# A change to a kernel

A Trainium2 kernel in Tile. Each change is traced through the code before it is run; then its result is given, and at the end why.

## The kernel

This version passes the check below. Parts that the changes do not touch are left out, as marked.

~~~python
from contextlib import ExitStack
import concourse.bass as bass
import concourse.tile as tile
from concourse import bass_isa, mybir
from concourse.masks import make_identity
from concourse._compat import with_exitstack
F32 = mybir.dt.float32
BF16 = mybir.dt.bfloat16
AF = mybir.ActivationFunctionType
ALU = mybir.AluOpType
AX = mybir.AxisListType
PSUM = bass.MemoryType.PSUM
DRAM = bass.MemoryType.DRAM
C = 128
HW = 28
T = HW * HW
HT = T // 2
MAGIC = 12582912.0
BN_EPS = 1e-5
VEC = dict(
    gamma1=1, beta1=1, gamma2=1, beta2=1,
    att_gamma=1, bq=1, bk=1,
# ... lines 23 to 31 left out
def columns(widths):
    at, out = 0, {}
    for name, w in widths.items():
        out[name] = (at, at + w)
        at += w
    return out, at
VEC_AT, NVEC = columns(VEC)
PK3_AT, NPK3 = columns(PK3)
PK4_AT, NPK4 = columns(PK4)
TOK_AT = columns(PK4 | PK4_TOK)[0]
def halves(ap):
    return ap.rearrange("p (h x) -> p h x", h=2)
@with_exitstack
def tile_kernel(ctx: ExitStack, tc: tile.TileContext, x, w1t, w2t, m2t, vecs, pk3, pk4, out):
    nc = tc.nc
    NB = x.shape[0]
    cpool = ctx.enter_context(tc.tile_pool(name="cpool", bufs=1))
    dram = ctx.enter_context(tc.tile_pool(name="dram", bufs=1, space=DRAM))
    vec = cpool.tile([C, NVEC], F32, name="vec")
    nc.sync.dma_start(vec, vecs)
    def v(name, i=0, p=C):
        a = VEC_AT[name][0] + i
        return vec[:p, a : a + 1]
    ident = cpool.tile([C, C], F32, name="ident")
    make_identity(nc, ident)
    eps = cpool.tile([C, 1], F32, name="eps")
    nc.vector.memset(eps, BN_EPS)
    x2d = [dram.tile([C, T], F32, name=f"x2d{b}") for b in range(NB)]
    utd = [dram.tile([C, 2, T], F32, name=f"utd{b}") for b in range(NB)]
    ztd = [dram.tile([C, 2, T], F32, name=f"ztd{b}") for b in range(NB)]
    c2d, s2, b2x15 = conv_block(tc, cpool, dram, x, w1t, w2t, m2t, v, eps)
    tables = Tables(tc)
# ... lines 64 to 66 left out
def bn_affine(nc, pool, stats, gamma, beta, unit, eps, name):
    mv = pool.tile([C, 2], F32, name=f"mv{name}")
    nc.vector.bn_aggr(mv, stats.rearrange("p n s -> p (n s)"))
    std = pool.tile([C, 1], F32, name=f"std{name}")
    nc.scalar.activation(std, mv[:, 1:2], AF.Sqrt, bias=eps, scale=unit * unit)
    rstd = pool.tile([C, 1], F32, name=f"rstd{name}")
    nc.vector.reciprocal(rstd, std)
    s = pool.tile([C, 1], F32, name=f"s{name}")
    nc.vector.tensor_scalar(s, rstd, gamma, unit, ALU.mult, ALU.mult)
    ms = pool.tile([C, 1], F32, name=f"ms{name}")
    nc.vector.tensor_mul(ms, mv[:, 0:1], s)
    b15 = pool.tile([C, 1], F32, name=f"b15{name}")
# ... lines 79 to 85 left out
        acc = ps[:, half, :HT].rearrange("p (h w) -> p h w", w=HW)
# ... lines 87 to 97 left out
def conv_block(tc, cpool, dram, x, w1t, w2t, m2t, v, eps):
    nc = tc.nc
    NB = x.shape[0]
    GRP = 2
    c1d = [dram.tile([C, GRP, T], F32, name=f"c1d{b}") for b in range(NB // GRP)]
    c2d = [dram.tile([C, T], F32, name=f"c2d{b}") for b in range(NB)]
    with ExitStack() as ctx:
        wp = ctx.enter_context(tc.tile_pool(name="wq", bufs=1))
        big = ctx.enter_context(tc.tile_pool(name="cv", bufs=3))
        ps = ctx.enter_context(tc.tile_pool(name="cvps", bufs=4, space=PSUM))
        def quantised(name, src, mask, dtype):
            w = wp.tile([C, 9 * C], F32, name="w", tag="wtmp", bufs=2)
            nc.sync.dma_start(w, src)
            if mask is not None:
                m = wp.tile([C, 9 * C], F32, name="m", tag="wtmp2")
                nc.sync.dma_start(m, mask)
                nc.vector.scalar_tensor_tensor(w, m, 0.5, w, ALU.is_gt, ALU.mult)
            t = wp.tile([C, 9 * C], F32, name="t", tag="wtmp3", bufs=2)
            nc.scalar.activation(t, w, AF.Tanh)
            mx = wp.tile([C, 1], F32, name=f"mx{name}")
            nc.vector.tensor_reduce(mx, t, AX.X, ALU.max, apply_absolute_value=True)
            mxa = wp.tile([C, 1], F32, name=f"mxa{name}")
            nc.gpsimd.partition_all_reduce(mxa, mx, C, bass_isa.ReduceOp.max)
            r = wp.tile([C, 1], F32, name=f"r{name}")
# ... lines 122 to 126 left out
            q = wp.tile([C, 9, C], dtype, name=f"q{name}")
# ... lines 128 to 131 left out
        st1 = wp.tile([C, NB * 2, 6], F32, name="st1")
        for g in range(NB // GRP):
            xt = big.tile([C, GRP, T], F32, name="xt")
            nc.sync.dma_start(xt, x[g * GRP : (g + 1) * GRP].rearrange("b c t -> c b t"))
            raw = big.tile([C, GRP, T], F32, name="raw")
            for k in range(GRP):
                acc = ps.tile([C, 2, 512], F32, name="acc")
# ... lines 139 to 144 left out
        s1x15 = wp.tile([C, 1], F32, name="s1x15")
        nc.vector.tensor_scalar(s1x15, s1, 15.0, None, ALU.mult)
        st2 = wp.tile([C, NB * 2, 6], F32, name="st2")
        for g in range(NB // GRP):
            ld = big.tile([C, GRP, T], F32, name="xt")
            nc.sync.dma_start(ld, c1d[g])
            act = big.tile([C, GRP, T], F32, name="act")
            nc.scalar.activation(act, ld, AF.Relu, bias=b1x15, scale=s1x15)
            nc.vector.tensor_scalar(act, act, 15.0, MAGIC, ALU.min, ALU.add)
            qa = big.tile([C, GRP, T], BF16, name="qa")
            nc.vector.tensor_scalar(qa, act, MAGIC, None, ALU.subtract)
            for k in range(GRP):
                acc = ps.tile([C, 2, 512], F32, name="acc")
                conv3x3(nc, acc, q2, qa[:, k, :])
                raw = big.tile([C, T], F32, name="raw2")
# ... lines 160 to 162 left out
                nc.sync.dma_start(c2d[g * GRP + k], raw)
        s2, b2x15 = bn_affine(nc, cpool, st2, v("gamma2"), v("beta2"), 1.0 / 225.0, eps, "2")
    return c2d, s2, b2x15
class Tables:
    def __init__(self, tc):
        self.tc, self.load, self.since = tc, None, []
    def behind(self, ins, others):
        for o in others:
            self.tc.add_manual_dep(
                ins.ins, o.ins.name,
                mybir.DependencyInfo(mybir.DependencyClass.NoSync, mybir.DependencyReason.DATA), reason="table",
            )
    def act(self, *args, **kw):
        ins = self.tc.nc.scalar.activation(*args, **kw)
        if args[2] in (AF.Exp, AF.Ln, AF.Silu):
            if self.load is not None:
                self.behind(ins, [self.load])
            self.since.append(ins)
    def use(self, name):
        ins = self.tc.nc.scalar.preload_act_table_set(name)
        self.behind(ins, self.since or ([] if self.load is None else [self.load]))
        self.load, self.since = ins, []
EXP_LN = "natural_log_exp_and_others"
SILU = "silu_and_others"
def attention_and_mamba(tc, tables, x, c2d, s2, b2x15, x2d, utd, ztd, pk3, pk4, vec, v, ident, eps):
    nc = tc.nc
    act = tables.act
    NB = x.shape[0]
    NT, TP = 7, 112
    NQ, NG = 5, 6
    QT, ET = T // 4, T // 8
    HW2 = HT + ET
    dram = tc.tile_pool(name="dram3", bufs=2, space=DRAM)
    with ExitStack() as ctx:
        dram = ctx.enter_context(dram)
        x1d = [dram.tile([C, T], F32, name=f"x1d{i}", bufs=1) for i in range(4)]
        wp = ctx.enter_context(tc.tile_pool(name="w3", bufs=1))
        pk = wp.tile([C, NPK3], F32, name="pk")
        nc.sync.dma_start(pk, pk3[:, :NPK3])
        def w(name, a=0, b=None, p=C):
            lo, hi = PK3_AT[name]
            return pk[:p, lo + a : (hi if b is None else lo + b)]
        mean_w = wp.tile([C, C], F32, name="mean_w")
        nc.vector.memset(mean_w, 1.0 / C)
        wxc = wp.tile([C, 256], F32, name="wxc")
        wz = wp.tile([C, 256], F32, name="wz")
        nc.sync.dma_start(wz, pk4[:, TOK_AT["Wz"][0] : TOK_AT["Wz"][1]])
        taps = wp.tile([C, 4, 160], F32, name="taps")
        winz = wp.tile([C, 160], F32, name="winz")
        bias = wp.tile([C, 2, 5], F32, name="bias")
        with tc.tile_pool(name="w3t", bufs=1) as tp, tc.tile_pool(name="w3p", bufs=1, space=PSUM) as pp:
            tmp2 = tp.tile([C, 256], F32, name="tmp2")
            nc.sync.dma_start(wxc, pk4[:, TOK_AT["P1"][0] : TOK_AT["P1"][1]])
            nc.sync.dma_start(tmp2, pk4[:, TOK_AT["P2"][0] : TOK_AT["P2"][1]])
            nc.vector.tensor_mul(wxc, wxc, tmp2)
            once = tp.tile([C, 960], F32, name="once")
            nc.sync.dma_start(once, pk3[:, NPK3:])
            cwr = once[:, :640].rearrange("p (k d) -> p k d", k=4)
            win = once[:, 640:]
            nc.vector.tensor_scalar(winz, win[:, 160:], v("norm_w"), None, ALU.mult)
            winx = tp.tile([C, 160], F32, name="winx")
            nc.vector.tensor_scalar(winx, win[:, :160], v("norm_w"), None, ALU.mult)
            nc.vector.tensor_tensor(taps, cwr, winx.unsqueeze(1).broadcast_to([C, 4, 160]), ALU.mult)
            inb_ps = pp.tile([C, 512], F32, name="inb_ps")
            inb = tp.tile([C, 4], F32, name="inb")
            for i, at in enumerate((0, 160)):
                nc.tensor.matmul(
                    inb_ps[:, i : i + 1], lhsT=win[:, at : at + C], rhs=v("norm_b"), start=True, stop=True
                )
                nc.vector.tensor_copy(inb[:, i : i + 1], inb_ps[:, i : i + 1])
            for i, at in enumerate((128, 288)):
                for j in range(4):
                    nc.tensor.matmul(
                        inb_ps[32 * j : 32 * j + 32, 2 + i : 3 + i], lhsT=win[:, at : at + 32], rhs=v("norm_b"),
                        start=True, stop=True,
                    )
                nc.vector.tensor_copy(inb[:, 2 + i : 3 + i], inb_ps[:, 2 + i : 3 + i])
            sums = tp.tile([C, 2, 4], F32, name="sums")
            for i, part in enumerate("AB"):
                nc.vector.tensor_copy(sums[:, i, 0:1], v(f"cw{part}", 0))
                for k in range(1, 4):
                    nc.vector.tensor_add(sums[:, i, k : k + 1], sums[:, i, k - 1 : k], v(f"cw{part}", k))
                nc.vector.tensor_scalar(sums[:, i], sums[:, i], inb[:, 2 * i : 2 * i + 1], None, ALU.mult)
                nc.vector.tensor_add(bias[:, i, 0:1], sums[:, i, 3:4], v(f"cb{part}"))
                nc.vector.tensor_copy(bias[:, i, 1:2], inb[:, 2 * i + 1 : 2 * i + 2])
                for t in range(3):
                    nc.vector.tensor_scalar(
                        bias[:, i, 2 + t : 3 + t], sums[:, i, 2 - t : 3 - t], -1.0, None, ALU.mult
                    )
        p2 = ctx.enter_context(tc.tile_pool(name="p3", bufs=2))
        p1 = ctx.enter_context(tc.tile_pool(name="p3b", bufs=1))
        st = ctx.enter_context(tc.tile_pool(name="st3", bufs=3))
        pss = ctx.enter_context(tc.tile_pool(name="pss3", bufs=1, space=PSUM))
        psb = ctx.enter_context(tc.tile_pool(name="psb3", bufs=2, space=PSUM))
        psh = ctx.enter_context(tc.tile_pool(name="psh3", bufs=1, space=PSUM))
        psy = ctx.enter_context(tc.tile_pool(name="psy3", bufs=1, space=PSUM))
        def wide_psum():
            return pss.tile([C, 2, 512], F32, name="wide")
        def bank():
            return psb.tile([C, 512], F32, name="bank")
        def product(dst, terms):
            for i, (lhsT, rhs) in enumerate(terms):
                nc.tensor.matmul(dst, lhsT=lhsT, rhs=rhs, start=(i == 0), stop=(i == len(terms) - 1))
        def quarters(dst, terms, first=True):
            for i, (lhsT, rhs) in enumerate(terms):
                for j in range(4):
                    nc.tensor.matmul(
                        dst[32 * j : 32 * j + 32], lhsT=lhsT, rhs=rhs[:, j * QT : (j + 1) * QT],
                        start=(first and i == 0), stop=(i == len(terms) - 1), skip_group_check=True,
                    )
        def product_q(dst, h, lhsT, lhsT4, ab):
            nc.tensor.matmul(dst, lhsT=lhsT, rhs=ab[:, h, :HT], start=True, stop=False)
            for k in range(2):
                nc.tensor.matmul(
                    dst[:, k * QT : (k + 1) * QT], lhsT=lhsT4(2 * h + k), rhs=ab[:, :, HT:], start=False, stop=(k == 1)
                )
        def eighths(m):
            return m.rearrange("p (h x) -> p h x", h=2)
        A = wp.tile([C, NG * NQ], F32, name="A")
        a0 = VEC_AT["Alog"][0]
        act(A, vec[:, a0 : a0 + NG * NQ], AF.Exp)
        nc.vector.tensor_scalar(A, A, -1.0, None, ALU.mult)
        fold = wp.tile([C, 32], F32, name="fold")
        for r in range(4):
            nc.vector.tensor_copy(fold[32 * r : 32 * r + 32, :], ident[32 * r : 32 * r + 32, 32 * r : 32 * r + 32])
        def tmp(name, n=T):
            return p2.tile([C, n], F32, name=name, tag="tmp", bufs=9)
        def both(name):
            return p2.tile([C, 2, HW2], F32, name=name, tag="both", bufs=3)
        HALF = [slice(h * HT, (h + 1) * HT) for h in range(2)]
        def attention(b):
            raw = tmp("raw")
            nc.sync.dma_start(raw, c2d[b])
            idn = tmp("idn")
            nc.sync.dma_start(idn, x[b])
            nc.vector.scalar_tensor_tensor(raw, raw, s2, idn, ALU.mult, ALU.add)
            act(raw, raw, AF.Relu, bias=b2x15, scale=15.0)
            nc.vector.tensor_scalar(raw, raw, 15.0, MAGIC, ALU.min, ALU.add)
            x0 = p1.tile([C, T], F32, name="x0")
            nc.vector.tensor_scalar(x0, raw, MAGIC, 1.0 / 15.0, ALU.subtract, ALU.mult)
            acc = wide_psum()
            for h in range(2):
                product(acc[:48, h, :HT], [(w("WqkT"), x0[:, HALF[h]])])
            qt = p1.tile([16, T], F32, name="qt")
            kt = p1.tile([16, T], F32, name="kt")
            act(halves(qt), acc[0:16, :, :HT], AF.Identity, bias=v("bq", p=16))
            k0 = VEC_AT["bk"][0]
            act(halves(kt), acc[32:48, :, :HT], AF.Identity, bias=vec[32:48, k0 : k0 + 1])
            yield
            vt_ps = wide_psum()[:TP]
            for j in range(NT):
                nc.tensor.matmul(
                    vt_ps[:, j // 4, (j % 4) * C : (j % 4 + 1) * C],
                    lhsT=x0[:, j * TP : (j + 1) * TP], rhs=w("WvT"), start=True, stop=True,
                )
            vt = p1.tile([TP, NT, C], F32, name="vt")
            for h, n in ((0, 4), (1, 3)):
                nc.vector.tensor_tensor(
                    vt[:, 4 * h : 4 * h + n, :],
                    vt_ps[:, h, : n * C].rearrange("p (j c) -> p j c", c=C),
                    w("bv", p=TP).unsqueeze(1).broadcast_to([TP, n, C]),
                    ALU.add,
                )
            yield
            x1 = p2.tile([C, T], F32, name="x1", bufs=3)
            rows = {}
            def transposed(i, h, n):
                e, rden, et = rows[i]
                tr = bank()[:TP]
                for j in range(n):
                    nc.tensor.matmul(
                        tr[:, j * TP : (j + 1) * TP], lhsT=e[:, (4 * h + j) * TP : (4 * h + j + 1) * TP],
                        rhs=ident[:TP, :TP], is_transpose=True,
                        start=(j == 0), stop=(j == n - 1), skip_group_check=True,
                    )
                act(et[:, 4 * h : 4 * h + n, :], tr[:, : n * TP].rearrange("p (j c) -> p j c", c=TP), AF.Copy)
            for i in range(NT + 1):
                if i < NT:
                    sc = wide_psum()[:TP]
                    for h in range(2):
                        product(sc[:, h, :HT], [(qt[:, i * TP : (i + 1) * TP], kt[:, HALF[h]])])
                    nmax = p2.tile([TP, 1], F32, name="nmax")
                    nc.vector.tensor_reduce(nmax, sc[:, :, :HT], AX.XY, ALU.max, negate=True)
                if i > 0:
                    transposed(i - 1, 0, 4)
                yield
                if i < NT:
                    e = p2.tile([TP, T], F32, name="e")
                    den = p2.tile([TP, 1], F32, name="den")
                    act(halves(e), sc[:, :, :HT], AF.Exp, bias=nmax, accum_out=den)
                    rden = p2.tile([TP, 1], F32, name="rden")
                    nc.vector.reciprocal(rden, den)
                    rows[i] = e, rden, p1.tile([TP, NT, TP], F32, name="et")
                if i > 0:
                    transposed(i - 1, 1, 3)
                yield
                if i > 0:
                    _, rden, et = rows.pop(i - 1)
                    av = bank()
                    for j in range(NT):
                        nc.tensor.matmul(
                            av[:TP, :C], lhsT=et[:, j, :], rhs=vt[:, j, :], start=(j == 0), stop=(j == NT - 1)
                        )
                    avn = p2.tile([TP, C], F32, name="avn")
                    act(avn, av[:TP, :C], AF.Copy, scale=rden)
                    nc.tensor.matmul(
                        av[:, C : C + TP], lhsT=avn, rhs=ident[:TP, :TP], is_transpose=True,
                        start=True, stop=True, skip_group_check=True,
                    )
                    cols = slice((i - 1) * TP, i * TP)
                    nc.vector.scalar_tensor_tensor(
                        x1[:, cols], av[:, C : C + TP], v("att_gamma"), x0[:, cols], ALU.mult, ALU.add
                    )
                    yield
            nc.sync.dma_start(x1d[b % 4], x1)
            return x1
        ready = []
        def silus(extra=()):
            tables.use(SILU)
            for m in extra:
                act(m, m, AF.Silu)
            for tok, dst in ready:
                act(tok, tok, AF.Silu)
                nc.sync.dma_start(dst, tok)
            ready.clear()
            tables.use(EXP_LN)
        def inputs(x1):
            s = tmp("s")
            swapped = x1.rearrange("p (h w) -> p w h", w=HW)
            s_wh = s.rearrange("p (w h) -> p w h", h=HW)
            act(s[0:32], x1[0:32], AF.Copy)
            act(s[32:64], x1[32:64, ::-1], AF.Copy)
            act(s_wh[64:96], swapped[64:96], AF.Copy)
            act(s_wh[96:128], swapped[96:128, ::-1, ::-1], AF.Copy)
            for h in range(2):
                acc = bank()[:, :HT]
                product(acc, [(mean_w, s[:, HALF[h]])])
                nc.vector.tensor_sub(s[:, HALF[h]], s[:, HALF[h]], acc)
            yield
            sq = tmp("sq")
            act(sq, s, AF.Square)
            for h in range(2):
                acc = bank()[:, :HT]
                product(acc, [(mean_w, sq[:, HALF[h]])])
                act(sq[:, HALF[h]], acc, AF.Ln, bias=eps)
            act(sq, sq, AF.Exp, scale=-0.5)
            yield
            xn = tmp("xn", T + 3)
            nc.gpsimd.memset(xn[:, 0:3], 0.0)
            nc.gpsimd.tensor_tensor(xn[:, 3:], s, sq, ALU.mult)
            yield
            shifted = [xn[:, k : k + T] for k in range(4)]
            u = p2.tile([C, 2, HW2], F32, name="u")
            z = p2.tile([C, 2, HW2], F32, name="z")
            acc = bank()
            quarters(acc[:, :QT], [(taps[:, k, C:], shifted[k]) for k in range(4)])
            quarters(acc[:, QT : 2 * QT], [(winz[:, C:], shifted[3])], first=False)
            act(u[:, :, HT:], eighths(acc[:, :QT]), AF.Identity, bias=bias[:, 1, 0:1])
            act(z[:, :, HT:], eighths(acc[:, QT : 2 * QT]), AF.Identity, bias=bias[:, 1, 1:2])
            nc.gpsimd.tensor_tensor(u[:32, 0, HT : HT + 3], u[:32, 0, HT : HT + 3], bias[:32, 1, 2:5], ALU.add)
            yield
            for h in range(2):
                acc = bank()[:, :HT]
                product(acc, [(taps[:, k, :C], shifted[k][:, HALF[h]]) for k in range(4)])
                act(u[:, h, :HT], acc, AF.Identity, bias=bias[:, 0, 0:1])
                yield
            nc.gpsimd.tensor_tensor(u[:, 0, 0:3], u[:, 0, 0:3], bias[:, 0, 2:5], ALU.add)
            for h in range(2):
                acc = bank()[:, :HT]
                product(acc, [(winz[:, :C], shifted[3][:, HALF[h]])])
                act(z[:, h, :HT], acc, AF.Identity, bias=bias[:, 0, 1:2])
            yield
            silus((u, z))
            yield
            dbc = p1.tile([56, T], F32, name="dbc")
            for h in range(2):
                acc = bank()[:56, :HT]
                product_q(acc, h, w("WxA"), lambda j: w("WxB", j * 56, (j + 1) * 56), u)
                act(dbc[:, HALF[h]], acc, AF.Copy)
            bcd = dram.tile([48, T], F32, name="bcd")
            nc.sync.dma_start(bcd, dbc[8:56])
            dt = dbc[:8]
            yield
            ab, pos = both("ab"), both("pos")
            for h in range(2):
                acc = bank()[:, :HT]
                product(acc, [(w("WdtT", 0, C, 8), dt[:, HALF[h]])])
                act(ab[:, h, :HT], acc, AF.Abs, bias=v("bdtA"))
                act(pos[:, h, :HT], acc, AF.Relu, bias=v("bdtA"))
            acc = bank()[:, :QT]
            quarters(acc, [(w("WdtT", C, 160, 8), dt)])
            act(ab[:, :, HT:], eighths(acc), AF.Abs, bias=v("bdtB"))
            act(pos[:, :, HT:], eighths(acc), AF.Relu, bias=v("bdtB"))
            yield
            act(ab, ab, AF.Exp, scale=-1.0)
            w1 = both("w1")
# ... lines 459 to 465 left out
            dud = dram.tile([2, 160, T], F32, name="dud")
            for m, src in enumerate((pos, ab)):
                nc.sync.dma_start(halves(dud[m, :C]), src[:, :, :HT])
                for j in range(4):
# ... lines 470 to 473 left out
        def rows_bc(b, g):
            bcd = given[b][2]
            for k, name in enumerate("BC"):
                t = p2.tile([C, T], F32, name=f"{name}r", bufs=2)
                n = 24 * k + 4 * g
                nc.sync.dma_start(t, bcd[n : n + 4, :].unsqueeze(1).broadcast_to([4, 32, T]))
                rows_of[name, b, g] = t
        def rows_d(b, q, k):
            name = ("dr", "ur")[k]
            t = p2.tile([C, T], F32, name=name, bufs=NQ)
            nc.sync.dma_start(t, given[b][3][k, 32 * q : 32 * q + 32, :].unsqueeze(0).broadcast_to([4, 32, T]))
            rows_of[name, b, q] = t
        def after(b, ys):
            z = given.pop(b)[1]
            x1 = tmp("x1r")
            nc.sync.dma_start(x1, x1d[b % 4])
            nc.gpsimd.tensor_tensor(ys, ys, z, ALU.mult)
            r = p1.tile([C, T], F32, name="r")
            r_hw = r.rearrange("p (h w) -> p w h", w=HW)
            back = r[:, ::-1]
            back_hw = r_hw[:, ::-1, ::-1]
            for h in range(2):
                acc = bank()[:, :HT]
                product_q(acc, h, w("WoutA"), lambda j: w("WoutB", j * C, (j + 1) * C), ys)
                half = acc.rearrange("p (w h) -> p w h", h=HW)
                act(r[0:32, HALF[h]], acc[0:32], AF.Copy)
                act(back[32:64, HALF[h]], acc[32:64], AF.Copy)
                act(r_hw[64:96, h * 14 : (h + 1) * 14], half[64:96], AF.Copy)
                act(back_hw[96:128, h * 14 : (h + 1) * 14], half[96:128], AF.Copy)
                yield
            x2 = p1.tile([C, T], F32, name="x2")
            for h in range(2):
                acc = bank()[:, :HT]
                product(acc, [(w("fwT"), r[:, HALF[h]])])
                nc.vector.scalar_tensor_tensor(x2[:, HALF[h]], acc, v("scale"), x1[:, HALF[h]], ALU.mult, ALU.add)
            nc.sync.dma_start(x2d[b], x2)
            yield
            for dst, weight, bt in ((utd, wxc, "cbT"), (ztd, wz, None)):
                for dh in range(2):
                    tok = tmp("tok")
                    for h in range(2):
                        acc = bank()[:, :HT]
                        product(acc, [(weight[:, dh * C : (dh + 1) * C], x2[:, HALF[h]])])
                        act(tok[:, HALF[h]], acc, AF.Identity, **(dict(bias=v(bt, dh)) if bt else {}))
                    ready.append((tok, dst[b][:, dh, :]))
                yield
        x1s, given, rows_of, decays, hs, cs, yps = {}, {}, {}, {}, {}, {}, {}
        idle = iter(())
        def at(n):
            b, n = divmod(n, NG * NQ)
            return (b,) + divmod(n, NQ)
        def on_gpsimd(g, q):
            return q == 1 or (q == 3 and g % 2 == 1)
        def in_psum(g, q):
            return q == 2 or (q == 4 and on_gpsimd(g, 3))
        def attend(b):
            x1s[b] = yield from attention(b)
        def prepare(b):
            given[b] = yield from inputs(x1s.pop(b))
        def inject(n):
            b, g, q = at(n)
            if n == 0:
                rows_bc(0, 0)
                for i in range(NQ):
                    for k in range(2):
                        rows_d(0, i, k)
            h = hs[n] = st.tile([C, T], F32, name="h", bufs=10)
            nc.gpsimd.tensor_tensor(h, rows_of["ur", b, q], rows_of["B", b, g], ALU.mult)
            if q == 0:
                nxt = (b, g + 1) if g + 1 < NG else (b + 1, 0)
                if nxt[0] < NB:
                    rows_bc(*nxt)
            if g == NG - 1 and b + 1 < NB:
                rows_d(b + 1, q, 1)
        def decay(n):
            b, g, q = at(n)
            if in_psum(g, q):
                a = psh.tile([C, 1024], F32, name="ah")[:, :T]
            else:
                a = st.tile([C, T], F32, name="a", bufs=4)
            k = g * NQ + q
            act(a, rows_of["dr", b, q], AF.Exp, scale=A[:, k : k + 1])
            decays[n] = a
            if g == NG - 1 and b + 1 < NB:
                rows_d(b + 1, q, 0)
        def scan(n):
            b, g, q = at(n)
            a, h = decays.pop(n), hs[n]
            if in_psum(g, q):
                state = a
            elif on_gpsimd(g, q):
                state = h
            else:
                state = psh.tile([C, 1024], F32, name="ah")[:, :T]
            nc.vector.tensor_tensor_scan(state, a, h, 0.0, ALU.mult, ALU.add)
            (nc.gpsimd if on_gpsimd(g, q) else nc.vector).tensor_tensor(h, state, rows_of["C", b, g], ALU.mult)
        def sums(n):
            b, g, q = at(n)
            if q == 3:
                if g == 0:
                    yps[b] = psy.tile([C, 2, 512], F32, name="y")
                for hf in range(2):
                    for i in range(4):
                        nc.tensor.matmul(
                            yps[b][32 * i : 32 * i + 32, hf, :HT], lhsT=fold, rhs=hs[n - 3 + i][:, HALF[hf]],
                            start=(g == 0), stop=False, skip_group_check=True,
                        )
                for i in range(4):
                    del hs[n - 3 + i]
            elif q == 4:
                h = hs.pop(n)
                for hf in range(2):
                    for j in range(4):
                        lo = j * QT + hf * ET
                        nc.tensor.matmul(
                            yps[b][32 * j : 32 * j + 32, hf, HT:HW2], lhsT=fold, rhs=h[:, lo : lo + ET],
                            start=False, stop=(g == NG - 1), skip_group_check=True,
                        )
        def result(b):
            u, y = given[b][0], yps.pop(b)
            yo = p1.tile([C, 2, HW2], F32, name="yo")
            nc.vector.scalar_tensor_tensor(yo[:, :, :HT], u[:, :, :HT], v("DA"), y[:, :, :HT], ALU.mult, ALU.add)
            nc.vector.scalar_tensor_tensor(yo[:, :, HT:], u[:, :, HT:], v("DB"), y[:, :, HT:HW2], ALU.mult, ALU.add)
            return yo
        for b in range(2):
            for _ in attend(b):
                pass
        for _ in prepare(0):
            pass
        AHEAD, NU = 5, NG * NQ
        total = NB * NU
        sides = [idle] * 3
        for n in range(-AHEAD, total):
            if n >= 0 and n % NU == 0:
                b = n // NU
                sides = [
                    after(b - 1, result(b - 1)) if b > 0 else idle,
                    prepare(b + 1) if b + 1 < NB else idle,
                    attend(b + 2) if b + 2 < NB else idle,
                ]
            if n + AHEAD < total:
                inject(n + AHEAD)
            if 0 <= n + 3 < total and not in_psum(*at(n + 3)[1:]):
                decay(n + 3)
            if n >= 0:
                scan(n)
            if 0 <= n + 2 < total and in_psum(*at(n + 2)[1:]):
                decay(n + 2)
            if n >= 0:
                sums(n)
                for steps in sides:
                    next(steps, None)
                if n % NU == NU - 1:
                    for steps in sides:
                        for _ in steps:
                            pass
        for _ in after(NB - 1, result(NB - 1)):
            pass
        silus()
def token_mamba(tc, tables, x2d, utd, ztd, pk4, v, ident, eps, out, NB):
    nc = tc.nc
    NPIX = NB * T
    G = 14
    NGRP = NPIX // (G * C)
    PX = G * C
    NS, ND, NK, DB = 16, 16, 8, 4
    NBLK = ND // DB
    F = DB * NS * G
    DG = DB * G
    chunks = [(g, min(4, G - g)) for g in range(0, G, 4)]
    dram = tc.tile_pool(name="dram4", bufs=1, space=DRAM)
    with ExitStack() as ctx:
        dram = ctx.enter_context(dram)
        wp = ctx.enter_context(tc.tile_pool(name="w4", bufs=1))
        A = wp.tile([C, 512], F32, name="A")
        pk = wp.tile([C, NPK4], F32, name="pk")
        nc.sync.dma_start(pk, pk4[:, :NPK4])
        ap = ctx.enter_context(tc.tile_pool(name="a4", bufs=2))
        p2 = ctx.enter_context(tc.tile_pool(name="p4", bufs=2))
        p1 = ctx.enter_context(tc.tile_pool(name="p4b", bufs=1))
        db = ctx.enter_context(tc.tile_pool(name="db4", bufs=5))
        cp = ctx.enter_context(tc.tile_pool(name="c4", bufs=4))
        xrp = ctx.enter_context(tc.tile_pool(name="xr4", bufs=4))
        ps = ctx.enter_context(tc.tile_pool(name="ps4", bufs=3, space=PSUM))
        psd = ctx.enter_context(tc.tile_pool(name="psd4", bufs=1, space=PSUM))
        psh = ctx.enter_context(tc.tile_pool(name="psh4", bufs=1, space=PSUM))
        psy = ctx.enter_context(tc.tile_pool(name="psy4", bufs=2, space=PSUM))
        def w(name, a=0, b=None):
            lo, hi = PK4_AT[name]
            return pk[:, lo + a : (hi if b is None else lo + b)]
        grp = wp.tile([C, C], F32, name="grp")
# ... lines 665 to 667 left out
        ygd = [dram.tile([C, PX], F32, name=f"ygd{i}") for i in range(2)]
# ... lines 669 to 671 left out
        def bank():
            return ps.tile([C, 512], F32, name="bank")
        xr = {}
        def finish_image(b):
            xo = xr.pop(b)
            stats = p2.tile([C, 2, 6], F32, name="stats")
            for h in range(2):
                nc.vector.bn_stats(stats[:, h, :], xo[:, h * HT : (h + 1) * HT])
            mv = p2.tile([C, 2], F32, name="mv")
# ... lines 681 to 683 left out
            sm = p2.tile([C, 8], F32, name="sm", bufs=4)
# ... lines 685 to 696 left out
            res = p1.tile([C, T], F32, name="res")
            nc.sync.dma_start(res, x2d[b])
            e = p1.tile([C, T], F32, name="gate")
# ... lines 700 to 707 left out
        def load_rows(src, k, dh, g, n):
            lo, hi = k * PX + g * C, k * PX + (g + n) * C
            t = cp.tile([C, 512], F32, name="rows", bufs=6)
            for b in range(lo // T, (hi - 1) // T + 1):
                p, q = max(lo, b * T), min(hi, (b + 1) * T)
                nc.sync.dma_start(t[:, p - lo : q - lo], src[b][:, dh, p - b * T : q - b * T])
            return t
        group = {}
        def x_proj(k):
            BC = p2.tile([C, NK, 2 * NS, G], F32, name="BC")
            BCf = BC.rearrange("p t j g -> p (t j) g")
            acc = psd.tile([C, 512], F32, name="dt")
# ... lines 720 to 741 left out
            small = p2.tile([C, 2, NK, G], F32, name="small")
            nc.vector.tensor_copy(small[:, 0].rearrange("p t g -> p (t g)"), acc[:, : NK * G])
            prod = p1.tile([C, NK, NS, G], F32, name="w1")
# ... lines 745 to 754 left out
        def of_tg(m):
            return m.unsqueeze(2).broadcast_to([C, NK, ND, G])
        def delta_u(k, dh):
            small = group[k][1]
            delta = p2.tile([C, NK, ND, G], F32, name="delta")
# ... lines 760 to 762 left out
            u = p2.tile([C, NK, ND, G], F32, name="u")
# ... lines 764 to 777 left out
            e = p1.tile([C, NK, ND, G], F32, name="e")
# ... lines 779 to 781 left out
            w1 = p1.tile([C, NK, ND, G], F32, name="w1")
# ... lines 783 to 791 left out
            diag = p1.tile([C, NK, ND, G], F32, name="diag")
            nc.vector.tensor_tensor(diag, u, of_tg(small[:, 1]), ALU.mult)
            half[k, dh] = delta, u, diag
        def exps(k, dh, i):
            delta = half[k, dh][0]
            a = ap.tile([C, NK - 1, DB, NS, G], F32, name="a")
            for d in range(DB):
                for n in range(NS):
                    col = (dh * ND + i * DB + d) * NS + n
                    act(a[:, :, d, n, :], delta[:, 1:, i * DB + d, :], AF.Exp, scale=A[:, col : col + 1])
            return a
        def block(k, dh, i, a, ysb):
            BC = group[k][0]
# ... lines 805 to 808 left out
            def B(t):
                return BC[:, t, :NS, :].rearrange("p n g -> p (n g)").unsqueeze(1).broadcast_to([C, DB, NS * G])
            def Cc(t):
                return BC[:, t, NS:, :].rearrange("p n g -> p (n g)").unsqueeze(1).broadcast_to([C, DB, NS * G])
            def of_dg(m):
                return m.unsqueeze(2).broadcast_to([C, DB, NS, G])
            def inject(t):
                x = db.tile([C, DB, NS, G], F32, name="db")
                nc.gpsimd.tensor_tensor(
                    x, of_dg(du[:, t, ds, :]), BC[:, t, :NS, :].unsqueeze(1).broadcast_to([C, DB, NS, G]), ALU.mult
                )
                return x
            at = lambda t: a[:, t - 1]
            h = psh.tile([C, 1024], F32, name="h")[:, :F]
            h_d = h.rearrange("p (d x) -> p d x", d=DB)
            late = p1.tile([C, 2, DB, NS, G], F32, name="late")
# ... lines 825 to 834 left out
            y = psy.tile([C, 512], F32, name="y")[:, : NK * DG]
# ... lines 836 to 842 left out
        def gate(k, dh, ysb):
            yf = ysb.rearrange("p t d g -> p (t d) g")
            for g, n in chunks:
# ... lines 846 to 853 left out
                yg = cp.tile([C, 512], F32, name="yg", bufs=3)
# ... lines 855 to 858 left out
                else:
                    yg0 = cp.tile([C, 512], F32, name="yg", bufs=3)
# ... lines 861 to 868 left out
                    while at < lo + m:
                        b, o = divmod(at, T)
                        c = min(lo + m - at, T - o)
                        if b not in xr:
                            xr[b] = xrp.tile([C, T], F32, name="xr")
# ... lines 874 to 876 left out
            if dh == 1:
                for b in sorted(xr):
                    if (b + 1) * T <= (k + 1) * PX:
                        yield from finish_image(b)
                        yield
        def take(steps, n):
            for _ in range(n):
                next(steps, None)
        halves_ = [(k, dh) for k in range(NGRP) for dh in range(2)]
        for _ in x_proj(0):
            pass
        for _ in delta_u(0, 0):
            pass
        a = exps(0, 0, 0)
        ends = iter(())
        for q, (k, dh) in enumerate(halves_):
            following = halves_[q + 1] if q + 1 < len(halves_) else None
            ysb = p1.tile([C, NK, ND, G], F32, name="ysb")
# ... lines 895 to 912 left out
        for _ in ends:
            pass
def pack(np, widths, parts):
    cols = []
    for name, width in widths.items():
        a = np.asarray(parts[name])
        a = a.reshape(a.shape[0], -1)
        assert a.shape[1] == width, name
        if a.shape[0] < C:
            a = np.concatenate([a, np.zeros((C - a.shape[0], width), np.float32)], 0)
        cols.append(a)
    return np.ascontiguousarray(np.concatenate(cols, 1))
def host_layout(np, i):
# ... lines 926 to 929 left out
    tail = lambda a: np.tile(a[C:], (4,) + (1,) * (a.ndim - 1))
# ... lines 931 to 933 left out
    vecs = dict(
        gamma1=f("L0_conv_gamma1"), beta1=f("L0_conv_beta1"), gamma2=f("L0_conv_gamma2"), beta2=f("L0_conv_beta2"),
        att_gamma=np.tile(f("L1_conv_gamma"), C), bq=f("L1_conv_bq"), bk=np.concatenate([np.zeros(32, np.float32), f("L1_conv_bk")]),
# ... lines 937 to 939 left out
        scale=np.tile(L2("scale"), C),
        Alog=alog.reshape(5, 32, 6, 4).transpose(3, 1, 2, 0).reshape(C, 30),
        cbT=np.tile(L3("conv_b").reshape(2, 16), 8).T, DT=np.tile(L3("D").reshape(2, 16), 8).T,
        gn_gamma=L3("gn_gamma"), gn_beta=L3("gn_beta"),
    )
    def by_quarter(a):
        out = np.zeros((4, 32, 4, a.shape[1]), np.float32)
        for j in range(4):
            out[j, :, j] = a
        return out.reshape(C, -1)
    W_x, W_out = L2("W_x").T, L2("W_out").T
    p3 = dict(
        WqkT=np.concatenate([f("L1_conv_Wq").T, np.zeros((C, 16), np.float32), f("L1_conv_Wk").T], 1), WvT=f("L1_conv_Wv").T, bv=full(f("L1_conv_bv")),
        WxA=W_x[:C], WxB=by_quarter(W_x[C:]), WdtT=L2("W_dt").T,
        WoutA=W_out[:C], WoutB=by_quarter(W_out[C:]), fwT=L2("fusion_w").T,
    )
# ... lines 956 to 984 left out
def kernel(**inputs):
# ... lines 986 to 990 left out
    given, args = {}, []
    for name, a in arrays.items():
        given[f"in_{name}"] = a
        args.append(nc.dram_tensor(f"in_{name}", a.shape, mybir.dt.from_np(a.dtype), kind="ExternalInput").ap())
    NB = arrays["x"].shape[0]
    out = nc.dram_tensor("out", (NB, C, T), F32, kind="ExternalOutput").ap()
# ... lines 997 to 1001 left out
~~~

## The check

Each version is built for the chip and then run in the instruction-level simulator with its race detector on. The run must end, and the outputs must be finite and agree with the reference within bounds. A version can fail by a data race, a semaphore race, a deadlock, NaN or inf, wrong values, a read of memory that it has not written, or a refusal by the build. The simulator fills memory that was never written with NaN and refuses most reads of bytes that still belong to an earlier tile. Tile gives a tile its slot at its first write; tiles of one tag take their slots in the order in which the code first writes them, while other ready work may be reordered; a deadlock over slots is found when the kernel is built.

## Change 1, to the kernel above

~~~diff
--- before.py
+++ after.py
@@ -178,9 +178,10 @@
             if self.load is not None:
                 self.behind(ins, [self.load])
             self.since.append(ins)
-    def use(self, name):
+        return ins
+    def use(self, name, after=()):
         ins = self.tc.nc.scalar.preload_act_table_set(name)
-        self.behind(ins, self.since or ([] if self.load is None else [self.load]))
+        self.behind(ins, (self.since or ([] if self.load is None else [self.load])) + list(after))
         self.load, self.since = ins, []
 EXP_LN = "natural_log_exp_and_others"
 SILU = "silu_and_others"
@@ -210,6 +211,8 @@
         taps = wp.tile([C, 4, 160], F32, name="taps")
         winz = wp.tile([C, 160], F32, name="winz")
         bias = wp.tile([C, 2, 5], F32, name="bias")
+        fixA = wp.tile([3, C], F32, name="fixA")
+        fixB = wp.tile([3, 32], F32, name="fixB")
         with tc.tile_pool(name="w3t", bufs=1) as tp, tc.tile_pool(name="w3p", bufs=1, space=PSUM) as pp:
             tmp2 = tp.tile([C, 256], F32, name="tmp2")
             nc.sync.dma_start(wxc, pk4[:, TOK_AT["P1"][0] : TOK_AT["P1"][1]])
@@ -249,6 +252,12 @@
                     nc.vector.tensor_scalar(
                         bias[:, i, 2 + t : 3 + t], sums[:, i, 2 - t : 3 - t], -1.0, None, ALU.mult
                     )
+            for i, (fix, n) in enumerate(((fixA, C), (fixB, 32))):
+                rows_ps = pp.tile([C, 512], F32, name=f"rows_ps{i}")
+                nc.tensor.matmul(
+                    rows_ps[:3, :n], lhsT=bias[:n, i, 2:5], rhs=ident[:n, :n], start=True, stop=True
+                )
+                nc.vector.tensor_copy(fix, rows_ps[:3, :n])
         p2 = ctx.enter_context(tc.tile_pool(name="p3", bufs=2))
         p1 = ctx.enter_context(tc.tile_pool(name="p3b", bufs=1))
         st = ctx.enter_context(tc.tile_pool(name="st3", bufs=3))
@@ -285,8 +294,15 @@
         fold = wp.tile([C, 32], F32, name="fold")
         for r in range(4):
             nc.vector.tensor_copy(fold[32 * r : 32 * r + 32, :], ident[32 * r : 32 * r + 32, 32 * r : 32 * r + 32])
-        def tmp(name, n=T):
-            return p2.tile([C, n], F32, name=name, tag="tmp", bufs=9)
+        DA = wp.tile([C, C], F32, name="DA")
+        DB = wp.tile([C, C], F32, name="DB")
+        nc.vector.tensor_scalar(DA, ident, v("DA"), None, ALU.mult)
+        nc.vector.tensor_scalar(DB, ident, v("DB"), None, ALU.mult)
+        xn = wp.tile([C, T + 3], F32, name="xn")
+        nc.vector.memset(xn[:, 0:3], 0.0)
+        shifted = [xn[:, k : k + T] for k in range(4)]
+        def tmp(name):
+            return p2.tile([C, T], F32, name=name, tag="tmp", bufs=8)
         def both(name):
             return p2.tile([C, 2, HW2], F32, name=name, tag="both", bufs=3)
         HALF = [slice(h * HT, (h + 1) * HT) for h in range(2)]
@@ -324,7 +340,7 @@
                     ALU.add,
                 )
             yield
-            x1 = p2.tile([C, T], F32, name="x1", bufs=3)
+            x1 = p2.tile([C, T], F32, name="x1")
             rows = {}
             def transposed(i, h, n):
                 e, rden, et = rows[i]
@@ -377,8 +393,8 @@
             nc.sync.dma_start(x1d[b % 4], x1)
             return x1
         ready = []
-        def silus(extra=()):
-            tables.use(SILU)
+        def silus(extra=(), after=()):
+            tables.use(SILU, after)
             for m in extra:
                 act(m, m, AF.Silu)
             for tok, dst in ready:
@@ -407,32 +423,34 @@
                 act(sq[:, HALF[h]], acc, AF.Ln, bias=eps)
             act(sq, sq, AF.Exp, scale=-0.5)
             yield
-            xn = tmp("xn", T + 3)
-            nc.gpsimd.memset(xn[:, 0:3], 0.0)
             nc.gpsimd.tensor_tensor(xn[:, 3:], s, sq, ALU.mult)
             yield
-            shifted = [xn[:, k : k + T] for k in range(4)]
             u = p2.tile([C, 2, HW2], F32, name="u")
-            z = p2.tile([C, 2, HW2], F32, name="z")
+            z = p2.tile([C, 2, HW2], F32, name="z", bufs=3)
             acc = bank()
             quarters(acc[:, :QT], [(taps[:, k, C:], shifted[k]) for k in range(4)])
+            nc.tensor.matmul(
+                acc[:32, 0:3], lhsT=fixB, rhs=ident[:3, :3], start=False, stop=True, skip_group_check=True
+            )
             quarters(acc[:, QT : 2 * QT], [(winz[:, C:], shifted[3])], first=False)
             act(u[:, :, HT:], eighths(acc[:, :QT]), AF.Identity, bias=bias[:, 1, 0:1])
             act(z[:, :, HT:], eighths(acc[:, QT : 2 * QT]), AF.Identity, bias=bias[:, 1, 1:2])
-            nc.gpsimd.tensor_tensor(u[:32, 0, HT : HT + 3], u[:32, 0, HT : HT + 3], bias[:32, 1, 2:5], ALU.add)
             yield
             for h in range(2):
                 acc = bank()[:, :HT]
                 product(acc, [(taps[:, k, :C], shifted[k][:, HALF[h]]) for k in range(4)])
+                if h == 0:
+                    nc.tensor.matmul(
+                        acc[:, 0:3], lhsT=fixA, rhs=ident[:3, :3], start=False, stop=True, skip_group_check=True
+                    )
                 act(u[:, h, :HT], acc, AF.Identity, bias=bias[:, 0, 0:1])
                 yield
-            nc.gpsimd.tensor_tensor(u[:, 0, 0:3], u[:, 0, 0:3], bias[:, 0, 2:5], ALU.add)
             for h in range(2):
                 acc = bank()[:, :HT]
                 product(acc, [(winz[:, :C], shifted[3][:, HALF[h]])])
-                act(z[:, h, :HT], acc, AF.Identity, bias=bias[:, 0, 1:2])
-            yield
-            silus((u, z))
+                last = act(z[:, h, :HT], acc, AF.Identity, bias=bias[:, 0, 1:2])
+            yield
+            silus((u, z), [last])
             yield
             dbc = p1.tile([56, T], F32, name="dbc")
             for h in range(2):
@@ -487,14 +505,15 @@
             z = given.pop(b)[1]
             x1 = tmp("x1r")
             nc.sync.dma_start(x1, x1d[b % 4])
-            nc.gpsimd.tensor_tensor(ys, ys, z, ALU.mult)
+            yo = p1.tile([C, 2, HW2], F32, name="yo")
+            nc.vector.tensor_tensor(yo, ys[:, :, :HW2], z, ALU.mult)
             r = p1.tile([C, T], F32, name="r")
             r_hw = r.rearrange("p (h w) -> p w h", w=HW)
             back = r[:, ::-1]
             back_hw = r_hw[:, ::-1, ::-1]
             for h in range(2):
                 acc = bank()[:, :HT]
-                product_q(acc, h, w("WoutA"), lambda j: w("WoutB", j * C, (j + 1) * C), ys)
+                product_q(acc, h, w("WoutA"), lambda j: w("WoutB", j * C, (j + 1) * C), yo)
                 half = acc.rearrange("p (w h) -> p w h", h=HW)
                 act(r[0:32, HALF[h]], acc[0:32], AF.Copy)
                 act(back[32:64, HALF[h]], acc[32:64], AF.Copy)
@@ -518,7 +537,6 @@
                     ready.append((tok, dst[b][:, dh, :]))
                 yield
         x1s, given, rows_of, decays, hs, cs, yps = {}, {}, {}, {}, {}, {}, {}
-        idle = iter(())
         def at(n):
             b, n = divmod(n, NG * NQ)
             return (b,) + divmod(n, NQ)
@@ -529,6 +547,8 @@
         def attend(b):
             x1s[b] = yield from attention(b)
         def prepare(b):
+            while b not in x1s:
+                yield
             given[b] = yield from inputs(x1s.pop(b))
         def inject(n):
             b, g, q = at(n)
@@ -550,7 +570,7 @@
             if in_psum(g, q):
                 a = psh.tile([C, 1024], F32, name="ah")[:, :T]
             else:
-                a = st.tile([C, T], F32, name="a", bufs=4)
+                a = st.tile([C, T], F32, name="a", bufs=5)
             k = g * NQ + q
             act(a, rows_of["dr", b, q], AF.Exp, scale=A[:, k : k + 1])
             decays[n] = a
@@ -572,11 +592,18 @@
             if q == 3:
                 if g == 0:
                     yps[b] = psy.tile([C, 2, 512], F32, name="y")
+                    u = given[b][0]
+                    for hf in range(2):
+                        for D, cols in ((DA, slice(0, HT)), (DB, slice(HT, HW2))):
+                            nc.tensor.matmul(
+                                yps[b][:, hf, cols], lhsT=D, rhs=u[:, hf, cols], start=(D is DA), stop=False,
+                                skip_group_check=True,
+                            )
                 for hf in range(2):
                     for i in range(4):
                         nc.tensor.matmul(
                             yps[b][32 * i : 32 * i + 32, hf, :HT], lhsT=fold, rhs=hs[n - 3 + i][:, HALF[hf]],
-                            start=(g == 0), stop=False, skip_group_check=True,
+                            start=False, stop=False, skip_group_check=True,
                         )
                 for i in range(4):
                     del hs[n - 3 + i]
@@ -589,12 +616,6 @@
                             yps[b][32 * j : 32 * j + 32, hf, HT:HW2], lhsT=fold, rhs=h[:, lo : lo + ET],
                             start=False, stop=(g == NG - 1), skip_group_check=True,
                         )
-        def result(b):
-            u, y = given[b][0], yps.pop(b)
-            yo = p1.tile([C, 2, HW2], F32, name="yo")
-            nc.vector.scalar_tensor_tensor(yo[:, :, :HT], u[:, :, :HT], v("DA"), y[:, :, :HT], ALU.mult, ALU.add)
-            nc.vector.scalar_tensor_tensor(yo[:, :, HT:], u[:, :, HT:], v("DB"), y[:, :, HT:HW2], ALU.mult, ALU.add)
-            return yo
         for b in range(2):
             for _ in attend(b):
                 pass
@@ -602,15 +623,16 @@
             pass
         AHEAD, NU = 5, NG * NQ
         total = NB * NU
-        sides = [idle] * 3
+        begin = {}
+        for b in range(NB):
+            begin.setdefault((b + 1) * NU, []).append(lambda b=b: after(b, yps.pop(b)))
+            if b >= 1:
+                begin.setdefault(max(0, (b - 2) * NU + NU // 2), []).append(lambda b=b: prepare(b))
+            if b >= 2:
+                begin.setdefault(max(0, (b - 2) * NU - NU // 2), []).append(lambda b=b: attend(b))
+        sides = []
         for n in range(-AHEAD, total):
-            if n >= 0 and n % NU == 0:
-                b = n // NU
-                sides = [
-                    after(b - 1, result(b - 1)) if b > 0 else idle,
-                    prepare(b + 1) if b + 1 < NB else idle,
-                    attend(b + 2) if b + 2 < NB else idle,
-                ]
+            sides += [steps() for steps in begin.get(n, ())]
             if n + AHEAD < total:
                 inject(n + AHEAD)
             if 0 <= n + 3 < total and not in_psum(*at(n + 3)[1:]):
@@ -621,14 +643,10 @@
                 decay(n + 2)
             if n >= 0:
                 sums(n)
-                for steps in sides:
-                    next(steps, None)
-                if n % NU == NU - 1:
-                    for steps in sides:
-                        for _ in steps:
-                            pass
-        for _ in after(NB - 1, result(NB - 1)):
-            pass
+                sides = [steps for steps in sides if next(steps, True) is None]
+        for steps in sides + [steps() for steps in begin[total]]:
+            for _ in steps:
+                pass
         silus()
 def token_mamba(tc, tables, x2d, utd, ztd, pk4, v, ident, eps, out, NB):
     nc = tc.nc
~~~

### Trace

1. Hunks in order.
- `act` returns its instruction; `use` gains `after`, extra NoSync edges.
- `fixA` [3,128] and `fixB` [3,32] in pool `w3`; `rows_ps0` and `rows_ps1` in `w3p`.
- `DA`, `DB` and a permanent `xn` in `w3`; tag `tmp` goes 9 to 8.
- `x1` goes 3 to 2 bufs; `z` goes 2 to 3; `a` goes 4 to 5.
- In `inputs`, two GpSimd fixes become matmuls into `acc`, and `last` feeds `silus`.
- `after` makes `yo` from PSUM `ys` and `z`; `result` is removed.
- `prepare` may poll `x1s`.
- `sums` opens `y` with the `DA`/`DB` products.
- The schedule uses `begin`, and the drain at the end of each image is gone.

2. Is the `y` group still correct? For `hf`, the DA product has `start=True` on columns 0:392 and covers all four quadrants. DB then writes 392:490 with `start=False`. Those bits are clear, so it overwrites. The fold products at q=3 and q=4 add. `lhsT=D` is diagonal, so row m gets D[m]·u[m], the term `result` used to form. The math holds.

3. Are the `fix` matmuls legal? `lhsT=bias[:n, i, 2:5]` is [n,3] and `ident[:n,:n]` is [n,n], so the output is [3,n]. Later `lhsT=fixB` [3,32] with `ident[:3,:3]` gives [32,3] at partitions 0:32, columns 0:3 of quarter 0. The old add touched `u[:32, 0, HT:HT+3]`, which `eighths` maps to the same columns. Bits there are set by the preceding quarters, so it accumulates. For `fixA`, `product` has written `acc[:, 0:3]` with `start`, and the addition follows it on TensorE. Pool `w3p` holds three one-bank tiles. This closes.

4. Who writes `xn[:, 0:3]`? `nc.vector.memset(xn[:, 0:3], 0.0)` does, once, before any `inputs`. The multiply writes only `xn[:, 3:]`, so the pad survives. A later image's multiply follows the earlier image's matmul reads through tracked dependencies on the tile.

5. `yo`: `nc.vector.tensor_tensor(yo, ys[:, :, :HW2], z, ALU.mult)` has one PSUM input and one SBUF input on VectorE, which is legal. All 490 columns per bank have been written. `after(b)` takes its first step at n=(b+1)·30, before `y` of b+1 is first written at n=(b+1)·30+3. The single `psy` buffer is free by then.

6. Trips of `begin`. For b=1, prepare starts at max(0,-15)=0. For b=2, prepare is at 15 and attend at max(0,-15)=0. For b=3, prepare is at 45 and attend at 30-15=15. For b=4, prepare is at 75 and attend at 45. `NB` is not printed, but four `x1d` tiles indexed `b % 4` and `NGRP = NB*784 // 1792` point well past 3 images (16 makes it exact).

7. How long does `attention` run? There are two yields before the loop, two at i=0, and three at each of i=1..7: 2+2+21=25 yields. It ends on the 26th `next`. Attend(2) runs n=0..25. Attend(3) starts at 15 and runs to 40. Attend(4) runs 45..70. So attends 2 and 3 overlap at n=15..25, only because the start of 2 was clamped to 0. The old loop started one attend per 30 trips and drained it, so no two ever overlapped.

8. Is the overlap harmless? `x0`, `qt`, `kt` and `vt` come from `p1`, bufs=1, and `wide` comes from `pss`, bufs=1. At n=15 attend(2) makes its 16th step, which is the third yield of i=4 (steps 14 to 16 belong to i=4). Later in that same trip attend(3) takes its first step: `x0 = p1.tile(...)`, its write, then `acc = wide_psum()` with `product(acc[:48, ...], x0...)`, then `qt` and `kt`. At n=16 attend(2) enters i=5 and asks for `sc = wide_psum()[:TP]`.

9. Follow the slots. `x0`(3) cannot have the only `x0` slot until `x0`(2) is released. The release waits for every accessor, including the `x1[:, cols]` instruction at i=7 (n=24), which reads `x0[:, cols]`. That chain needs `sc`(2, i=5) and `sc`(2, i=6), since `e` comes from `sc`. Tag `wide` is first written in code order, so `acc`(3), from n=15, precedes `sc`(2,5), from n=16. `acc`(3) is written by a matmul reading `x0`(3).

10. Could reordering of ready work escape this? Attend(2)'s matmul for `sc`(2,5) has `qt`(2) and `kt`(2) ready, but its `wide` slot comes after `acc`(3) in tag order. `acc`(3) needs `x0`(3), `x0`(3) needs the release of `x0`(2), and that release needs `sc`(2,5). The circle is complete. A second one exists through `qt`: even with `acc`(3) written, its reader writes `qt`(3), whose slot waits for `qt`(2), read by the `sc`(2,5) matmul. Each tag has a single buffer, so nothing breaks either circle.

11. Remaining deadlines. `rows_d(1,0,1)` is called at n=20. Prepare(1) starts at 0 as before, with the same yields in the printed part of `inputs`. Prepare(2) polls from 15. At n=25 attend(2) stands ahead of it in `sides`, so `inputs` starts then, with 25 steps before n=50. `inputs` is partly left out, but the old code had to finish within 20.

12. Other depths. `u`(2) is written at about n=28 and `u`(0) is last read at n=3, so two buffers suffice. `z`(0), `z`(1) and `z`(2) are live together near n=30, and three are given. For `x1`, image 3 follows image 1, which prepare(1) has already read. In `tmp`, four `tok` tiles wait from about n=34 to the silus at about n=52, which leaves four for others.

13. SBUF growth is about 5.5 KB per partition: `tmp` with `xn` about -0.1, `x1` -3.1, `z` +3.9, `a` +3.1, constants +1.7 KB. The total cannot be formed from the printed lines, so some risk of a space refusal stays open.

14. Weighing. The arithmetic rewrites and `y` timing hold. The overlap of attends 2 and 3 over one-buffer tags `x0`, `qt` and `wide` gives a circular slot wait on every schedule that keeps tag order, to be found at the build. Lack of space is only possible. The forecast is a deadlock.

Verdict before the run: it deadlocks (chance of passing: 6 in 100).

### Result

The version deadlocked.

~~~text
DeadlockException: Deadlock detected!
Tile x0_5019 (needed by I-5020, InstTensorScalarPtr from kernel.py::318) is waiting for a slot of tag 'x0' (without tag= or offset=, a tile's tag is its name) of pool 'p3b' (bufs=1); all of that tag's slots are held by x0_4574.
Tile Cr_5705 (needed by I-5706, InstDMACopy from kernel.py::497) is waiting for a slot of tag 'Cr' (without tag= or offset=, a tile's tag is its name) of pool 'p3' (bufs=2); all of that tag's slots are held by Cr_5319, Cr_5487.
Tile h_5817 (needed by I-5818, InstTensorTensor from kernel.py::561) is waiting for a slot of tag 'h' (without tag= or offset=, a tile's tag is its name) of pool 'st3' (bufs=10); all of that tag's slots are held by h_5483, h_5527, h_5558, h_5587, h_5646, h_5701, h_5730, h_5760, h_5774, h_5793.
Tile Br_5873 (needed by I-5874, InstDMACopy from kernel.py::497) is waiting for a slot of tag 'Br' (without tag= or offset=, a tile's tag is its name) of pool 'p3' (bufs=2); all of that tag's slots are held by Br_5703, Br_5819.
If the tiles on a line above must be live at the same time, raise bufs= for their tag or give some of them another tag.
  line 1015, in kernel: with tile.TileContext(nc, schedule_with_timeline_sim=True) as tc:
~~~

## Trying a fix

Steps 8 to 10 found it: `x0_5019` is the third attention's `x0` (image 3), `x0_4574` image 2's. Attends need 26 separate trips. The same slip awaits in `tmp`: after the last `prepare`, three `after` calls make 12 `tok` tiles for 8 slots, so a flush is needed.

~~~diff
--- before.py
+++ after.py
@@ -630,5 +630,5 @@
                 begin.setdefault(max(0, (b - 2) * NU + NU // 2), []).append(lambda b=b: prepare(b))
             if b >= 2:
-                begin.setdefault(max(0, (b - 2) * NU - NU // 2), []).append(lambda b=b: attend(b))
+                begin.setdefault(max((b - 2) * 26, (b - 2) * NU - NU // 2), []).append(lambda b=b: attend(b))
         sides = []
         for n in range(-AHEAD, total):
@@ -645,4 +645,5 @@
                 sums(n)
                 sides = [steps for steps in sides if next(steps, True) is None]
+        silus()
         for steps in sides + [steps() for steps in begin[total]]:
             for _ in steps:
~~~

Attends now start at 0, 26, 52, 78 and 105, then every 30; each takes 26 trips, so none overlap. `prepare(3)` starts at 51, with its deadline at 80. The added `silus()` frees eight `tok` tiles before the last `after` asks for `x1r`; until then they fill `tmp` exactly, and `x1r` has been read before the last four. Space in SBUF and left-out lines remain a risk; a pass is likelier than not. Chance of passing: 76 in 100.

The patched version passed the check.

The run confirms in the simulator, not on a chip, that the patch cures the fault, and that SBUF space suffices. Starts 15, 45 and 75 move to 26, 52 and 78. "third attention's `x0`" should be the fourth (image 3 likely); "`prepare(3)` starts at 51" means `inputs`; polling starts at 45. The flush adds a table swap and was not tested alone; its 12 tiles assume enough images. That `tmp` would deadlock without the flush is not shown. The last `silus` puts its table load only behind earlier activations, none of which needs the last `after`. By the printed lines the first eight `tok` tiles could therefore be passed through `Silu`, stored and freed while `x1r` waits. The literal 26 follows the yields.

## Why change 1 failed

The rule is that, where the next tile of its tag can get no other slot, an instance's slot must come free without help from an access that itself has to wait for the next first write of its tag, directly or through the order of first writes in another tag. An access that is only written later in the code may still free the slot. In the kernel that passes, `Cr` has two slots, and the trip n=0 calls `rows_bc(0, 2)` before `scan(0)` reads the first `Cr`. First writes in code order come from the check's statement of Tile; that a slot stays held until the last access of its tile is how Tile releases tiles, and the message shows only that it is held.

The original kernel was protected by one `attend` per 30 trips and the drain at `n % NU == NU - 1`.

On a chip. The build stops while the instructions are being ordered, so no program exists and nothing reaches a chip.

The trace in hindsight. Steps 7 to 10 decided it, and their counts hold. The message confirms the `x0` wait of step 9; the `wide` and `qt` links of step 10 are not named there and stay derived. Step 6's image count was inferred, since `NB` is not printed. Step 11's deadline for `inputs` rests partly on left-out lines; the patched version's pass shows that it was met there. Step 12 counts four waiting `tok` tiles in mid-run and leaves out the end, where no later `prepare` calls `silus`. Step 13's space sum is settled: the patched version has the same tiles and built.

To carry over. When generators are rescheduled to start at computed steps, compute each start after clamping and each length in yields; if two instances of one generator overlap, follow every tag they share that has too few slots for both, in code order of first writes, for a circular wait. Then count the tiles that queue up at the end, after the last call that empties the queue; if they outnumber the slots, see whether the work that empties it can run while the next tile waits.
